# Loading of the x batches on the SP queue: row blocks and residual rows split into separate helpers, and the start-up order of the loads

A Trainium2 kernel in raw Bass, reviewed for correctness before it was run.

## The reference

~~~python
import numpy as np
import jax
import jax.numpy as jnp
def _softmax(x, axis=-1):
    return jax.nn.softmax(x, axis=axis)
def _gelu(x):
    return jax.nn.gelu(x, approximate=True)
def _silu(x):
    return jax.nn.silu(x)
def _sigmoid(x):
    return jax.nn.sigmoid(x)
def _layernorm(x, axis=-1, eps=1e-05):
    m = jnp.mean(x, axis=axis, keepdims=True)
    v = jnp.var(x, axis=axis, keepdims=True)
    return (x - m) / jnp.sqrt(v + eps)
def _scatter_add(tgt, idx, src, axis=0):
    return tgt.at[idx].add(src)
def _segment_sum(src, seg, n):
    return jax.ops.segment_sum(src, seg, n)
kernel_name = 'mk_cond_resid_d2_seqx_r4_fa9c6d'
def setup_inputs(seed: int=0):
    np.random.seed(seed)
    _w = jnp.asarray
    def _rec_inputs():
        import jax
        import jax.numpy as jnp
        _rk = jax.random.key(seed)
        x = -7.109e-05 + 0.9999 * jax.random.normal(jax.random.fold_in(_rk, 1), (8, 256, 1024), jnp.float32)
        _lenS = 256 - jax.random.randint(jax.random.fold_in(_rk, 7), (8,), 0, max(1, 256 // 4) + 1, jnp.int32)
        _lenS2 = 256 - jax.random.randint(jax.random.fold_in(_rk, 8), (8,), 0, max(1, 256 // 4) + 1, jnp.int32)
        itok_B_1_14 = jax.random.randint(jax.random.fold_in(_rk, 11), (8,), 1, 15, jnp.int32)
        itok_B_3_7 = jax.random.randint(jax.random.fold_in(_rk, 12), (8,), 3, 8, jnp.int32)
        return (x, itok_B_1_14, itok_B_3_7)
    x, itok_B_1_14, itok_B_3_7 = _rec_inputs()
    def _L0_cond_setup():
        import jax, jax.numpy as jnp
        import numpy as np
        B, S, D_IN = (8, 512, 1024)
        A, D_OUT = (16, 1024)
        key = jax.random.key(seed)
        k1, k2, k3 = jax.random.split(key, 3)
        x = jax.random.normal(k1, (B, S, D_IN), dtype=jnp.float32)
        weight = jax.random.normal(k2, (A, D_OUT, D_IN), dtype=jnp.float32) * 0.02
        adapter_ids = jax.random.randint(k3, (B,), 0, A, dtype=jnp.int64)
        return {'x': x, 'weight': weight, 'adapter_ids': adapter_ids}
    _L0_cond_all = _L0_cond_setup()
    _L0_cond_in = {k: v for k, v in _L0_cond_all.items() if k in ('weight',)}
    del _L0_cond_all
    def _L1_cond_setup():
        import jax, jax.numpy as jnp
        import numpy as np
        MAX_LORAS, OUT, IN = (8, 1024, 1024)
        B, S = (4, 512)
        key = jax.random.key(seed)
        k1, k2, k3 = jax.random.split(key, 3)
        x = jax.random.normal(k1, (B, S, IN), dtype=jnp.float32)
        weight = jax.random.normal(k2, (MAX_LORAS, OUT, IN), dtype=jnp.float32) * 0.02
        adapter_ids = jax.random.randint(k3, (B,), 0, MAX_LORAS, dtype=jnp.int32)
        return {'x': x, 'weight': weight, 'adapter_ids': adapter_ids}
    _L1_cond_all = _L1_cond_setup()
    _L1_cond_in = {k: v for k, v in _L1_cond_all.items() if k in ('weight',)}
    del _L1_cond_all
    return {'x': x, 'itok_B_1_14': itok_B_1_14, 'itok_B_3_7': itok_B_3_7, 'L0_cond_weight': _L0_cond_in['weight'], 'L1_cond_weight': _L1_cond_in['weight']}
def reference(x, itok_B_1_14, itok_B_3_7, L0_cond_weight, L1_cond_weight):
    import jax
    import jax.numpy as jnp
    def _L0_cond_ref(x, weight, adapter_ids):
        import jax, jax.numpy as jnp
        import numpy as np
        B, S, D_IN = (8, 512, 1024)
        A, D_OUT = (16, 1024)
        w = weight[adapter_ids]
        return jnp.einsum('bij,bkj->bik', x, w)
    def _L1_cond_ref(x, weight, adapter_ids):
        import jax, jax.numpy as jnp
        import numpy as np
        MAX_LORAS, OUT, IN = (8, 1024, 1024)
        B, S = (4, 512)
        w = weight[adapter_ids]
        return jnp.einsum('bsi,boi->bso', x, w)
    x = x + _L0_cond_ref(x, L0_cond_weight, itok_B_1_14)
    x = x + _L1_cond_ref(x, L1_cond_weight, itok_B_3_7)
    return x
_drawn_inputs = setup_inputs
def setup_inputs(seed=0):
    import zlib
    import numpy as np
    out = dict(_drawn_inputs(seed))
    spreads = {}
    factors = {}
    for name, (base, spread) in spreads.items():
        noise = np.random.default_rng([zlib.crc32(name.encode()), seed]).standard_normal(out[name].shape)
        drawn = base * np.exp(spread * noise) if base else spread * noise
        out[name] = jnp.asarray(drawn.astype(out[name].dtype))
    for name, factor in factors.items():
        out[name] = (out[name] * factor).astype(out[name].dtype)
    return out
~~~

## The kernel before

This version passed the check below.

~~~python
from contextlib import ExitStack
import concourse.bass as bass
from concourse import mybir
from concourse.alu_op_type import AluOpType as ALU
F32 = mybir.dt.float32
F32R = mybir.dt.float32r
P = 128
QUADRANTS = 4
BLOCK = P // QUADRANTS
BANK = 512
RING = 4
LEAD = 3
WARM_UP = 20
ROWS_AT = 4
def residual_adapters(nc, x, ids0, ids1, weights0, weights1, out):
    B, S, D = x.shape
    A0, A1 = weights0.shape[0], weights1.shape[0]
    ROWS = S // P
    TILES = D // P
    HALVES = D // BANK
    PAIRS = TILES // 2
    UNITS = HALVES * PAIRS
    WIDE = D // QUADRANTS
    LAST = 2 * B - 1
    ADDS = HALVES * ROWS
    IN_BLOCKS = 16 * QUADRANTS
    RELAID = 16 * QUADRANTS * QUADRANTS
    assert ROWS == 2 and HALVES == 2 and PAIRS == RING and TILES * BLOCK == WIDE and ROWS_AT + PAIRS == UNITS
    with ExitStack() as ctx:
        def sb(name, shape, dtype):
            return ctx.enter_context(nc.sbuf_tensor(name, shape, dtype))
        def sem(name):
            return ctx.enter_context(nc.semaphore(name))
        raw = [[sb(f"raw{s}{h}", [P, BANK // BLOCK, WIDE], F32) for h in range(HALVES)] for s in range(2)]
        blocks = [sb(f"blocks{s}", [P, S // BLOCK, WIDE], F32) for s in range(2)]
        kept = [sb(f"kept{s}", [P, ROWS, D], F32) for s in range(2)]
        a_hi = [sb(f"a_hi{s}", [P, TILES, S], F32R) for s in range(2)]
        a_lo = [sb(f"a_lo{s}", [P, TILES, S], F32R) for s in range(2)]
        turned = sb("turned", [P, RING, 2, BANK], F32)
        w_hi = sb("w_hi", [P, RING, 2, BANK], F32R)
        w_lo = sb("w_lo", [P, RING, 2, BANK], F32R)
        warm = sb("warm", [P, BANK], mybir.dt.bfloat16)
        mid_rows = sb("mid_rows", [P, ROWS, D], F32)
        out_rows = sb("out_rows", [P, ROWS, D], F32)
        acc = [[ctx.enter_context(nc.psum_tensor(f"acc{h}{i}", [P, BANK], F32)) for i in range(ROWS)]
               for h in range(HALVES)]
        a_turned = [ctx.enter_context(nc.psum_tensor(f"a_turned{g}", [P, 2, S], F32)) for g in range(PAIRS)]
        raw_landed = [[sem(f"raw_landed{s}{h}") for h in range(HALVES)] for s in range(2)]
        start_landed = [[sem(f"start_landed{h}{part}") for part in range(2)] for h in range(HALVES)]
        x0_blocks_landed = [sem(f"x0_blocks_landed{part}") for part in range(2)]
        x_blocks_landed = sem("x_blocks_landed")
        x0_landed = sem("x0_landed")
        x_landed = sem("x_landed")
        warm_ready = sem("warm_ready")
        relaid = sem("relaid")
        mid_kept = sem("mid_kept")
        w_turned = sem("w_turned")
        w_hi_ready = sem("w_hi_ready")
        w_lo_ready = sem("w_lo_ready")
        rows_turned = sem("rows_turned")
        a_hi_ready = sem("a_hi_ready")
        a_lo_ready = sem("a_lo_ready")
        multiplied = sem("multiplied")
        first_rows_closed = sem("first_rows_closed")
        added = sem("added")
        stored = [sem(f"stored{h}") for h in range(HALVES)]
        def load_first_x(queue, part):
            for q in range(QUADRANTS):
                cols = slice(part * (WIDE // 2), (part + 1) * (WIDE // 2))
                queue.dma_start(blocks[0][BLOCK * q:BLOCK * (q + 1), :, cols],
                                x[0, :, WIDE * q:WIDE * (q + 1)].rearrange("(c r) j -> r c j", r=BLOCK)[:, :, cols]
                                ).then_inc(x0_blocks_landed[part], 16)
        block = ctx.enter_context(nc.Block())
        @block.sync
        def _(sp):
            def load_weights(weights, adapter, parity, h, first=0, last=WIDE, landed=None):
                for q in range(QUADRANTS):
                    sp.dma_start(
                        raw[parity][h][BLOCK * q:BLOCK * (q + 1), :, first:last],
                        weights[adapter, BANK * h:BANK * (h + 1), WIDE * q + first:WIDE * q + last]
                        .rearrange("(b k) j -> k b j", k=BLOCK),
                    ).then_inc(landed or raw_landed[parity][h], 16)
            def adapter_of(ids, b, count):
                return sp.value_load(ids[0:1, bass.ds(b, 1)], min_val=0, max_val=count - 1)
            def next_weights(stage, parity, weights, adapter, h):
                sp.wait_ge(w_turned, UNITS * stage + PAIRS * (h + 1))
                load_weights(weights, adapter, parity, h)
            def load_x(b, parity, landed, blocks_landed):
                for q in range(QUADRANTS):
                    sp.dma_start(blocks[parity][BLOCK * q:BLOCK * (q + 1), :, :],
                                 x[b, :, WIDE * q:WIDE * (q + 1)].rearrange("(c r) j -> r c j", r=BLOCK)
                                 ).then_inc(blocks_landed, 16)
                sp.dma_start(kept[parity][:, :, :], x[b].rearrange("(i p) j -> p i j", p=P)).then_inc(landed, 16)
            def relay(stage, h, parity):
                sp.wait_ge(added, ADDS * stage + ROWS * (h + 1))
                for q in range(QUADRANTS // HALVES * h, QUADRANTS // HALVES * (h + 1)):
                    for g in range(QUADRANTS):
                        sp.dma_start(blocks[parity][BLOCK * q:BLOCK * (q + 1), g:S // BLOCK:QUADRANTS, :],
                                     mid_rows[BLOCK * g:BLOCK * (g + 1), :, WIDE * q:WIDE * (q + 1)]
                                     ).then_inc(relaid, 16)
            def store(b, stage, h, tiles=slice(0, ROWS)):
                sp.wait_ge(added, ADDS * stage + ROWS * h + tiles.stop)
                cols = slice(BANK * h, BANK * (h + 1))
                sp.dma_start(out[b, :, cols].rearrange("(i p) k -> p i k", p=P)[:, tiles],
                             out_rows[:, tiles, cols]).then_inc(stored[h], 16)
            adapter = adapter_of(ids0, 0, A0)
            load_weights(weights0, adapter, 0, 0, 0, WIDE // 2, start_landed[0][0])
            load_first_x(sp, 1)
            load_weights(weights0, adapter, 0, 0, WIDE // 2, WIDE, start_landed[0][1])
            load_weights(weights0, adapter, 0, 1, 0, WIDE // 2, start_landed[1][0])
            load_weights(weights0, adapter, 0, 1, WIDE // 2, WIDE, start_landed[1][1])
            sp.dma_start(kept[0][:, :, :], x[0].rearrange("(i p) j -> p i j", p=P)).then_inc(x0_landed, 16)
            load_x(1, 1, x_landed, x_blocks_landed)
            adapter = adapter_of(ids0, 1, A0)
            load_weights(weights0, adapter, 1, 0)
            load_weights(weights0, adapter, 1, 1)
            adapter = adapter_of(ids1, 0, A1)
            next_weights(0, 0, weights1, adapter, 0)
            next_weights(0, 0, weights1, adapter, 1)
            relay(0, 0, 0)
            relay(0, 1, 0)
            with sp.Fori(0, B - 2) as b:
                adapter = adapter_of(ids0, b + 2, A0)
                next_weights(2 * b + 1, 1, weights0, adapter, 0)
                next_weights(2 * b + 1, 1, weights0, adapter, 1)
                adapter = adapter_of(ids1, b + 1, A1)
                sp.wait_ge(rows_turned, PAIRS * (2 * b + 3))
                relay(2 * b + 1, 0, 0)
                relay(2 * b + 1, 1, 0)
                load_x(b + 2, 1, x_landed, x_blocks_landed)
                next_weights(2 * b + 2, 0, weights1, adapter, 0)
                store(b, 2 * b + 2, 0)
                next_weights(2 * b + 2, 0, weights1, adapter, 1)
                store(b, 2 * b + 2, 1)
            adapter = adapter_of(ids1, B - 1, A1)
            next_weights(LAST - 2, 1, weights1, adapter, 0)
            next_weights(LAST - 2, 1, weights1, adapter, 1)
            relay(LAST - 2, 0, 1)
            relay(LAST - 2, 1, 1)
            for h in range(HALVES):
                store(B - 2, LAST - 1, h)
            store(B - 1, LAST, 0)
            for i in range(ROWS):
                store(B - 1, LAST, 1, slice(i, i + 1))
            sp.wait_ge(stored[0], 16 * B)
            sp.wait_ge(stored[1], 16 * (B - 1 + ROWS))
        @block.vector
        def _(dve):
            def turn_weights(stage, parity, u):
                h, pair = u // PAIRS, u % PAIRS
                if isinstance(stage, int) and stage == 0:
                    if pair % 2 == 0:
                        dve.wait_ge(start_landed[h][pair // 2], IN_BLOCKS)
                elif pair == 0:
                    dve.wait_ge(raw_landed[parity][h], (stage + parity) * (IN_BLOCKS // 2))
                if not (isinstance(stage, int) and stage == 0 and u < RING):
                    dve.wait_ge(w_lo_ready, UNITS * stage + u + 1 - RING)
                nc.vector.transpose(
                    turned[:, u % RING, :, :].rearrange("p t (b k) -> p t b k", k=BLOCK),
                    raw[parity][h][:, :, 2 * BLOCK * pair:2 * BLOCK * (pair + 1)]
                    .rearrange("p b (t r) -> p t b r", t=2),
                ).then_inc(w_turned, 1)
            def turn_rows(parity, g):
                nc.vector.transpose(
                    a_turned[g][:, :, :].rearrange("p t (c k) -> p t c k", k=BLOCK),
                    blocks[parity][:, :, 2 * BLOCK * g:2 * BLOCK * (g + 1)].rearrange("p c (t r) -> p t c r", t=2),
                ).then_inc(rows_turned, 1)
            def row_remainders(stage, parity, g):
                dve.wait_ge(a_hi_ready, PAIRS * stage + g + 1)
                nc.vector.tensor_tensor(a_lo[parity][:, 2 * g:2 * g + 2, :], a_turned[g][:, :, :],
                                        a_hi[parity][:, 2 * g:2 * g + 2, :].bitcast(F32),
                                        ALU.subtract).then_inc(a_lo_ready, 1)
            def add_rows(parity, h, i, result):
                cols = slice(BANK * h, BANK * (h + 1))
                nc.vector.tensor_tensor(result[:, i, cols], acc[h][i][:, :], kept[parity][:, i, cols],
                                        ALU.add).then_inc(added, 1)
            def add_half(stage, parity, h, kept_landed, result, batch):
                dve.wait_ge(multiplied, UNITS * stage + PAIRS * (h + 1))
                if h == 0:
                    dve.wait_ge(*kept_landed)
                if result is out_rows:
                    if not (isinstance(batch, int) and batch == 0):
                        dve.wait_ge(stored[h], 16 * batch)
                elif h == 0 and not (isinstance(batch, int) and batch == 0):
                    dve.wait_ge(relaid, RELAID * batch)
                    dve.wait_ge(mid_kept, ROWS * batch)
                for i in range(ROWS):
                    add_rows(parity, h, i, result)
            def run_stage(stage, parity, mine, before, next_blocks):
                for u in range(UNITS):
                    if u + LEAD < UNITS:
                        turn_weights(stage, parity, u + LEAD)
                    elif next_blocks:
                        turn_weights(stage + 1, 1 - parity, u + LEAD - UNITS)
                    if u == 0 and before:
                        add_half(stage - 1, 1 - parity, 1, *before)
                        row_remainders(stage, parity, PAIRS - 1)
                    if u == PAIRS:
                        add_half(stage, parity, 0, *mine)
                    if u >= ROWS_AT and next_blocks:
                        if u == ROWS_AT:
                            dve.wait_ge(*next_blocks)
                        turn_rows(1 - parity, u - ROWS_AT)
                        if u > ROWS_AT:
                            row_remainders(stage + 1, 1 - parity, u - ROWS_AT - 1)
            def l0(b, landed=x_landed):
                return (landed, 16 if landed is x0_landed else 16 * b), mid_rows, b
            def l1(b):
                return (mid_kept, ROWS * (b + 1)), out_rows, b
            for part in range(2):
                dve.wait_ge(x0_blocks_landed[part], IN_BLOCKS)
                for g in (2 * part, 2 * part + 1):
                    turn_rows(0, g)
                if part == 0:
                    turn_weights(0, 0, 0)
                    turn_weights(0, 0, 1)
                for g in (2 * part, 2 * part + 1):
                    row_remainders(0, 0, g)
            turn_weights(0, 0, 2)
            run_stage(0, 0, l0(0, x0_landed), None, (x_blocks_landed, IN_BLOCKS))
            run_stage(1, 1, l0(1), l0(0, x0_landed), (relaid, RELAID))
            run_stage(2, 0, l1(0), l0(1), (x_blocks_landed, IN_BLOCKS * 2))
            run_stage(3, 1, l0(2), l1(0), (relaid, RELAID * 2))
            with dve.Fori(1, B - 2) as b:
                run_stage(2 * b + 2, 0, l1(b), l0(b + 1), (x_blocks_landed, IN_BLOCKS * (b + 2)))
                run_stage(2 * b + 3, 1, l0(b + 2), l1(b), (relaid, RELAID * (b + 2)))
            run_stage(LAST - 1, 0, l1(B - 2), l0(B - 1), (relaid, RELAID * B))
            run_stage(LAST, 1, l1(B - 1), l1(B - 2), None)
            dve.wait_ge(stored[1], 16 * (B - 1))
            dve.wait_ge(first_rows_closed, 1)
            add_rows(1, 1, 0, out_rows)
            dve.wait_ge(multiplied, UNITS * (LAST + 1))
            add_rows(1, 1, 1, out_rows)
        @block.scalar
        def _(act):
            def round_weights(stage, u):
                if not (isinstance(stage, int) and stage == 0 and u < RING):
                    act.wait_ge(multiplied, UNITS * stage + u + 1 - RING)
                act.wait_ge(w_turned, UNITS * stage + u + 1)
                nc.scalar.copy(w_hi[:, u % RING, :, :], turned[:, u % RING, :, :]).then_inc(w_hi_ready, 1)
            def round_rows(stage, parity, g):
                act.wait_ge(rows_turned, PAIRS * stage + g + 1)
                nc.scalar.copy(a_hi[parity][:, 2 * g:2 * g + 2, :], a_turned[g][:, :, :]).then_inc(a_hi_ready, 1)
            def run_stage(stage, parity, keeps, last=False):
                for u in range(UNITS):
                    if u + LEAD < UNITS:
                        round_weights(stage, u + LEAD)
                    elif not last:
                        round_weights(stage + 1, u + LEAD - UNITS)
                    if u < ROWS and keeps:
                        if u == 0:
                            act.wait_ge(added, ADDS * stage)
                        nc.scalar.copy(kept[1 - parity][:, u, :], mid_rows[:, u, :]).then_inc(mid_kept, 1)
                    if u >= ROWS_AT and not last:
                        round_rows(stage + 1, 1 - parity, u - ROWS_AT)
            load_first_x(act, 0)
            for g in (0, 1):
                round_rows(0, 0, g)
            for u in (0, 1):
                round_weights(0, u)
            for g in (2, 3):
                round_rows(0, 0, g)
            round_weights(0, 2)
            run_stage(0, 0, keeps=False)
            with act.Fori(0, B - 2) as b:
                run_stage(2 * b + 1, 1, keeps=True)
                run_stage(2 * b + 2, 0, keeps=False)
            run_stage(LAST - 2, 1, keeps=True)
            run_stage(LAST - 1, 0, keeps=True)
            run_stage(LAST, 1, keeps=False, last=True)
        @block.gpsimd
        def _(pool):
            nc.gpsimd.memset(warm[:, :], 0.0).then_inc(warm_ready, 1)
            with pool.Fori(0, (LAST + 1) * UNITS // RING) as turn_of_ring:
                for slot in range(RING):
                    pool.wait_ge(w_hi_ready, RING * turn_of_ring + slot + 1)
                    nc.gpsimd.tensor_tensor(w_lo[:, slot, :, :], turned[:, slot, :, :],
                                            w_hi[:, slot, :, :].bitcast(F32), ALU.subtract).then_inc(w_lo_ready, 1)
        @block.tensor
        def _(pe):
            def run_stage(stage, parity, last=False):
                for u in range(UNITS):
                    h, pair = u // PAIRS, u % PAIRS
                    if h == 0:
                        pe.wait_ge(a_lo_ready, PAIRS * stage + pair + 1)
                    if pair == 0 and not (isinstance(stage, int) and stage == 0):
                        pe.wait_ge(added, ADDS * (stage - 1) + ROWS * (h + 1))
                    pe.wait_ge(w_lo_ready, UNITS * stage + u + 1)
                    for i in range(ROWS):
                        mine = slice(P * i, P * (i + 1))
                        for t in range(2):
                            tile = 2 * pair + t
                            hi, lo = a_hi[parity][:, tile, mine], a_lo[parity][:, tile, mine]
                            done = None
                            for rows, weights in ((hi, w_hi), (hi, w_lo), (lo, w_hi)):
                                done = pe.matmul(acc[h][i][:, :], rows, weights[:, u % RING, t, :],
                                                 start=tile == 0 and rows is hi and weights is w_hi,
                                                 stop=tile == TILES - 1 and rows is lo)
                        if last and u == UNITS - 1 and i == 0:
                            done.then_inc(first_rows_closed, 1)
                    done.then_inc(multiplied, 1)
            pe.wait_ge(warm_ready, 1)
            for _ in range(WARM_UP):
                pe.matmul(acc[0][0][:, :], warm[:, 0:P], warm[:, :], start=True, stop=True)
            run_stage(0, 0)
            with pe.Fori(0, B - 1) as b:
                run_stage(2 * b + 1, 1)
                run_stage(2 * b + 2, 0)
            run_stage(LAST, 1, last=True)
def kernel(x, itok_B_1_14, itok_B_3_7, L0_cond_weight, L1_cond_weight):
    import numpy as np
    import concourse.bacc as bacc
    from concourse.bass_utils import run_bass_kernel_spmd
    nc = bacc.Bacc("TRN2", target_bir_lowering=False, num_devices=1)
    arrays = {
        "x": np.ascontiguousarray(x),
        "ids0": np.ascontiguousarray(itok_B_1_14).reshape(1, -1),
        "ids1": np.ascontiguousarray(itok_B_3_7).reshape(1, -1),
        "weights0": np.ascontiguousarray(L0_cond_weight),
        "weights1": np.ascontiguousarray(L1_cond_weight),
    }
    ins = [nc.dram_tensor(n, a.shape, mybir.dt.from_np(a.dtype), kind="ExternalInput").ap()
           for n, a in arrays.items()]
    out = nc.dram_tensor("out", arrays["x"].shape, F32, kind="ExternalOutput").ap()
    residual_adapters(nc, *ins, out)
    return run_bass_kernel_spmd(nc, [arrays], core_ids=[0]).results[0]["out"]
~~~

## The change

The x load for a batch is split in two: `load_x_blocks` fetches the 32-row blocks that the Vector engine transposes, and `load_x_kept` fetches the plain rows that are added back as the residual. At start-up the residual rows of batch 1 are not needed until the first half of stage 1 has been multiplied. Their load therefore moves behind the first half of batch 1's weights, which are needed sooner. The steady loop keeps its old order, and the start-up load of batch 0's rows now goes through the same helper.

~~~diff
--- before.py
+++ after.py
@@ -84,13 +84,14 @@
                 return sp.value_load(ids[0:1, bass.ds(b, 1)], min_val=0, max_val=count - 1)
             def next_weights(stage, parity, weights, adapter, h):
                 sp.wait_ge(w_turned, UNITS * stage + PAIRS * (h + 1))
                 load_weights(weights, adapter, parity, h)
-            def load_x(b, parity, landed, blocks_landed):
+            def load_x_blocks(b):
                 for q in range(QUADRANTS):
-                    sp.dma_start(blocks[parity][BLOCK * q:BLOCK * (q + 1), :, :],
+                    sp.dma_start(blocks[1][BLOCK * q:BLOCK * (q + 1), :, :],
                                  x[b, :, WIDE * q:WIDE * (q + 1)].rearrange("(c r) j -> r c j", r=BLOCK)
-                                 ).then_inc(blocks_landed, 16)
+                                 ).then_inc(x_blocks_landed, 16)
+            def load_x_kept(b, parity, landed):
                 sp.dma_start(kept[parity][:, :, :], x[b].rearrange("(i p) j -> p i j", p=P)).then_inc(landed, 16)
             def relay(stage, h, parity):
                 sp.wait_ge(added, ADDS * stage + ROWS * (h + 1))
                 for q in range(QUADRANTS // HALVES * h, QUADRANTS // HALVES * (h + 1)):
@@ -108,12 +109,13 @@
             load_first_x(sp, 1)
             load_weights(weights0, adapter, 0, 0, WIDE // 2, WIDE, start_landed[0][1])
             load_weights(weights0, adapter, 0, 1, 0, WIDE // 2, start_landed[1][0])
             load_weights(weights0, adapter, 0, 1, WIDE // 2, WIDE, start_landed[1][1])
-            sp.dma_start(kept[0][:, :, :], x[0].rearrange("(i p) j -> p i j", p=P)).then_inc(x0_landed, 16)
-            load_x(1, 1, x_landed, x_blocks_landed)
+            load_x_kept(0, 0, x0_landed)
+            load_x_blocks(1)
             adapter = adapter_of(ids0, 1, A0)
             load_weights(weights0, adapter, 1, 0)
+            load_x_kept(1, 1, x_landed)
             load_weights(weights0, adapter, 1, 1)
             adapter = adapter_of(ids1, 0, A1)
             next_weights(0, 0, weights1, adapter, 0)
             next_weights(0, 0, weights1, adapter, 1)
@@ -126,9 +128,10 @@
                 adapter = adapter_of(ids1, b + 1, A1)
                 sp.wait_ge(rows_turned, PAIRS * (2 * b + 3))
                 relay(2 * b + 1, 0, 0)
                 relay(2 * b + 1, 1, 0)
-                load_x(b + 2, 1, x_landed, x_blocks_landed)
+                load_x_blocks(b + 2)
+                load_x_kept(b + 2, 1, x_landed)
                 next_weights(2 * b + 2, 0, weights1, adapter, 0)
                 store(b, 2 * b + 2, 0)
                 next_weights(2 * b + 2, 0, weights1, adapter, 1)
                 store(b, 2 * b + 2, 1)
~~~

## The check

The check is the build for the chip, then a run in the instruction-level simulator with its race detector on. The run must end, and the outputs must be finite and agree with the reference within bounds. The ways it can end:

A. it passes
B. a data race: two accesses to the same memory (SBUF, PSUM or DRAM) that nothing orders, a PSUM bank conflict among them
C. a semaphore race: a wait that different increments can meet, or an increment or clear that is not ordered with a wait and can change what the wait sees
D. deadlock or hang: instructions wait on each other for ever, whether the build finds the cycle, the simulator stops, or the run times out
E. NaN or inf turns up in an output or on the way
F. wrong values: finite, but they differ from the reference by more than the check allows
G. a read of memory that was never written or still holds another tile's data, or an access out of bounds
H. the build refuses the kernel: no space, an operand or instruction that the hardware rules do not allow, or a check of the builder such as low-precision accumulation
I. the chip stops the program with an error

## The review, before the run

Only the SP program changes. The risk lies in orderings that relied on the old issue order, and in mistakes made while splitting the helper.

**`kept[1]`, the buffer whose load moved.** The first writer is now `load_x_kept(1, 1, x_landed)`, issued between the two halves of batch 1's weights. Its first reader is `add_half` of stage 1, h = 0, which runs `dve.wait_ge(*kept_landed)` with `l0(1)`, so x_landed >= 16. That is this DMA's own full count, so its place in the queue does not matter. The h = 1 adds follow on the same engine without a further wait on x_landed, as before.

The second writer is `load_x_kept(b + 2, 1, x_landed)` at b = 0. It follows `relay(1, 1, 0)`, which waits added >= 4·1 + 2·2 = 8. That covers all four adds of stage 1, so both the reads and the first DMA are finished.

ScalarE writes `kept[1 - parity]`. In odd stages this is `kept[0]`. It is `kept[1]` only in stage LAST - 1, after `added` reaches ADDS·14, so it is far from the moved load.

**x_landed counts.** There is one +16 at start-up and one per trip for b = 0..5. The waits are 16·b for batches 1 to 7, ending at 112 = 16·7. The increment to 32 is issued only after stage 1's adds, which follow the wait for 16. No two loads in flight share this semaphore.

**`blocks[1]`.** The helper now fixes parity 1. Both old calls passed 1, in `load_x(1, 1, ...)` and `load_x(b + 2, 1, ...)`, so the destination is unchanged. Each call still adds 4·16 = 64 = IN_BLOCKS, against waits of 64, 128 and IN_BLOCKS·(b + 2). Overwriting is guarded by `sp.wait_ge(rows_turned, PAIRS * (2 * b + 3))`. At b = 0 this is 12, so the rows of stages 0 to 2 have been transposed, and stage 1 was the last to read `blocks[1]`.

**`kept[0]` and x0_landed.** `load_x_kept(0, 0, x0_landed)` expands to the same DMA as the deleted line, with one +16 against the wait of 16. ScalarE's first copy into `kept[0]` waits added >= 4, after stage 0's reads.

**Weights.** The halves for parity 1 still go to `raw[1][0]` and `raw[1][1]`, 64 increments each. The stage 1 wait is (1 + 1)·32 = 64. `adapter` holds the ids0[1] value across the inserted load. That load uses the Python index 1 and reassigns nothing, and the next `adapter_of` comes after both halves.

**Deadlock.** No SP wait lies between the old and new positions of the moved DMA; the first is in `next_weights(0, 0, ...)`. The same DMAs are queued before that wait, so none now depends on later progress. The loop order of blocks, kept, `next_weights` and store is identical.

**Names and shapes.** No call to `load_x` remains. `load_x_blocks` closes over `x_blocks_landed`, defined earlier. The patterns, dtypes and partition ranges are copied unchanged. `kept` is [128, 2, 1024], matching `"(i p) j -> p i j"`.

**PSUM and rounding.** The accumulators and `a_turned` use eight full banks. Their handoffs through `multiplied`, `added`, `rows_turned` and `a_hi_ready` are untouched. The hi/lo float32r products are unchanged, so the numerics are those of the passing version.

**Timing shift.** `kept[1]` lands a little later, and `raw[1][0]` a little earlier. Both consumers wait on a semaphore fed only by their own load. The Trainium skill's DMA page says that sharing a queue does not order completions, and neither consumer relied on the old order.

The place that deserves the least trust is the delayed `kept[1]` load against its stage 1 reader; the x_landed wait closes it.

A 96%, B 1%, C 1%, D 0.5%, E 0.2%, F 0.5%, G 0.3%, H 0.4%, I 0.1%

Forecast: A.

## The result

The version passed the check.

## Why

The change touches only the SP program. It holds because each reader waits on the load's completion count, and no SP wait stands between the old and new places of the moved load.

**First fill of `kept[1]`.** The writer is `load_x_kept(1, 1, x_landed)`. The first reader is `add_half` of stage 1, which runs `dve.wait_ge(*kept_landed)` with `l0(1)`, so x_landed >= 16. The only earlier increment of x_landed is this DMA's own. The two adds of the second half follow on the same engine.

**Second fill of `kept[1]`.** In SP order, at b = 0, `relay(1, 1, 0)` waits added >= 4·1 + 2·2 = 8 and `load_x_kept(b + 2, 1, x_landed)` follows. Each add carries `.then_inc(added, 1)`, so 8 means the four adds of stage 1 have finished reading. The first load had landed before them. The rise of x_landed towards 32 is therefore ordered after the wait for 16. In all, x_landed gets 16 + 6·16 = 112, and batch 7 waits for 16·7 = 112.

**`blocks[1]`.** Both old calls of `load_x` passed parity 1, so fixing it in `load_x_blocks` changes no address. x_blocks_landed gets 64 + 6·64 = 448, and the last wait, at b = 5, is 64·7 = 448. The overwrite at b = 0 stands behind rows_turned >= 12, and the reads of batch 1's blocks end at count 8.

**`raw[1][1]`.** `load_x_kept(1, 1, x_landed)` does not reassign `adapter`. The second half of the weights still uses the id read by `adapter_of(ids0, 1, A0)`.

**Progress.** The first SP wait after the moved load is the w_turned wait in `next_weights(0, 0, weights1, adapter, 0)`, as before. The SP loads before that wait are issued without waiting on another engine.

Three slips show the margin; all are not run:

- Suppose the moved load stood behind `sp.wait_ge(rows_turned, PAIRS * (2 * b + 3))` at b = 0, which needs 12. In the Vector code of stage 1, `add_half` at u = PAIRS precedes the first `turn_rows` for stage 2. DVE would stop at x_landed >= 16 with rows_turned at 8, SP would stop at 12, and neither could move.
- Had the split left out the loop's `load_x_kept(b + 2, 1, x_landed)`, x_landed would stay at 16 and stage 3 would wait for 32 for ever.
- Had the load of batch 1 been given `x0_landed`, two loads would feed that semaphore. Stage 0's wait for 16 could then be met by parts of both, and x_landed would fall short of its waits.

The version before passed and this one passed. That confirms the outcome, but no run isolates any one of these orderings. No timing is shown, so whether the new order brings the weights in sooner is not settled.

## On a chip

The pass leaves open how the loads finish on silicon, where the Trainium skill's DMA page says that neither a shared queue nor a shared engine orders completions. The code waits for full counts on the loads that were reordered, so it does not lean on issue order there. No chip run or timing is shown.

## The review in hindsight

The forecast was right. The deciding step was to trace `kept[1]` from the moved load to its reader through `dve.wait_ge(*kept_landed)`, and then to the next writer through added >= 8. The check that no SP wait lies between the old and new positions closed the hang.

One sentence is loose: "Both consumers wait on a semaphore fed only by their own load." x_landed and `raw_landed[1][0]` are fed again by later loads. The review worked out the later increments for x_landed but not for `raw_landed[1][0]`. There, `next_weights(1, 1, ...)` at b = 0 waits w_turned >= 8 + 4 = 12. DVE passes that count only after its wait of 64 on the first load, so the gap does no harm.

"so its place in the queue does not matter" is also too wide taken alone. A place behind the rows_turned wait would hang, and the deadlock paragraph is what rules that out.

## What to carry to other kernels

When a DMA moves within a queue, find its first reader and check that the reader waits for that load's full completion count, because queue order does not order completions. Then list the waits on the issuing engine between the old and new positions, and check that none needs the moved data, directly or through another engine, and, where the load moves earlier, that none of them protected the bytes it overwrites. When a helper is split, recount every semaphore's increments against its waits over all trips, and check that values fixed inside the new helper match every old call.
